# A change to a kernel

A Trainium2 kernel in raw Bass. Each change is traced through the code before it is run; then its result is given, and at the end why.

## The inputs

From the reference program:

~~~python
kernel_name = 'mk_flamingo_gated_d2_seqx_r8_0dd4af'
~~~

The reference program's inputs, by name, type and shape:

~~~text
x: float32 [16, 128, 128]
ctx_1024: float32 [16, 128, 128]
g_xattn: float32 [2]
g_ffn: float32 [2]
L0_xattn_Wk_w: float32 [128, 128]
L0_xattn_Wk_b: float32 [128]
L0_xattn_Wq_w: float32 [128, 128]
L0_xattn_Wq_b: float32 [128]
L0_xattn_Wv_w: float32 [128, 128]
L0_xattn_Wv_b: float32 [128]
L0_xattn_Wo_w: float32 [128, 128]
L0_xattn_Wo_b: float32 [128]
L0_ffn_gate_kernel: float32 [128, 8]
L0_ffn_w0_kernel: float32 [8, 128, 256]
L0_ffn_w1_kernel: float32 [8, 128, 256]
L0_ffn_wo_kernel: float32 [8, 256, 128]
L1_xattn_w_cq: float32 [128]
L1_xattn_b_cq: float32 []
L1_xattn_w_c: float32 [128]
L1_xattn_b_c: float32 []
L1_xattn_w_q: float32 [128]
L1_xattn_b_q: float32 []
L1_xattn_W_l: float32 [128, 512]
L1_xattn_b_l: float32 [128]
L1_ffn_w_gate: float32 [512, 128]
L1_ffn_w_up: float32 [512, 128]
L1_ffn_w_down: float32 [128, 512]
~~~

## The kernel

This version passes the check below. Parts that the changes do not touch are left out, as marked.

~~~python
from contextlib import ExitStack
import concourse.bass as bass
from concourse import mybir
ALU = mybir.AluOpType
ACT = mybir.ActivationFunctionType
AX = mybir.AxisListType
F32 = mybir.dt.float32
F32R = mybir.dt.float32r
BF16 = mybir.dt.bfloat16
U32 = mybir.dt.uint32
P = 128
BATCH = 16
PAIRS = BATCH // 2
TOK = 2 * P
HEADS = 16
DH = P // HEADS
HALF = P // 2
EXPERTS = 8
# ... lines 19 to 24 stand in the diff
NI = INNER // P
EPS = 1e-5
# ... lines 27 to 57 stand in the diff
    "dve.m_h": (265, 276, 289, 313, 325, 335, 345, 362, 363), "dve.logits": 272, "dve.top2": 280,
    "dve.weights": 292, "dve.weights_sum": 295, "dve.y": (299, 314, 323, 330, 339, 357, 364, 367),
    "dve.f_max": 393, "dve.f_ainv": 400, "dve.f_max_max": 409, "dve.f_q2c": 428, "dve.x3": 440,
# ... lines 61 to 66 stand in the diff
    def __init__(self, c):
        self.c = c
        self.first = c == 0
    def count(self, per_pair, k):
        return self.c * per_pair + k
    def before(self):
        return Pair(self.c - 1)
    def after(self):
        return Pair(self.c + 1) if self.c + 1 < PAIRS else None
    def rows(self):
        return slice(self.c, self.c + 1)
def order(engine):
    steps = []
    for step, at in AT.items():
# ... lines 81 to 87 stand in the diff
    if value > 0:
        eng.wait_ge(sem, value)
def build(nc, A, out):
    ctx = ExitStack()
    with ctx:
        def sb(name, shape, dt=F32):
            return ctx.enter_context(nc.sbuf_tensor(name, shape, dt))
        def bank(name, shape=(P, 512)):
            return ctx.enter_context(nc.psum_tensor(name, list(shape), F32))
        def sem(name):
            return ctx.enter_context(nc.semaphore(name))
        wqkv_raw = sb("wqkv_raw", [P, 3, P])
        wqkv_hi = sb("wqkv_hi", [P, 3, P], F32R)
        wqkv_lo = sb("wqkv_lo", [P, 3, P], F32R)
        bqk = sb("bqk", [P, 2])
        bv_row = sb("bv_row", [1, P])
        wo_t = sb("wo_t", [P, P])
        bo_row = sb("bo_row", [1, P])
        gains = sb("gains", [P, 4])
        th = sb("th", [P, 4])
        th_half = sb("th_half", [P, 1])
        w01_raw = sb("w01_raw", [P, 2, TILES * P])
        w01_hi = sb("w01_hi", [P, 2, TILES * P], F32R)
        w01_lo = sb("w01_lo", [P, 2, TILES * P], F32R)
        wdn = sb("wdn", [P, TILES, P])
        gate_raw = sb("gate_raw", [P, EXPERTS])
        gate_hi = sb("gate_hi", [P, EXPERTS], F32R)
        gate_lo = sb("gate_lo", [P, EXPERTS], F32R)
        wcq = sb("wcq", [P, 3])
        bsum3 = sb("bsum3", [P, 3])
        bsum = sb("bsum", [P, 1])
        wl = sb("wl", [P, 4, P])
        bl_all = sb("bl_all", [P, P])
        wf_raw = sb("wf_raw", [P, 3, INNER])
        wf_r = sb("wf_r", [P, 3, INNER])
        wf_t = sb("wf_t", [P, 3, INNER])
        wf_q = sb("wf_q", [P, 3, INNER], BF16)
        wabs = sb("wabs", [P, 3])
        wmean = sb("wmean", [P, 3])
        wscale = sb("wscale", [P, 3])
        cg = sb("cg", [P, 3])
        ident = sb("ident", [P, P])
        ident_bf = sb("ident_bf", [P, P], BF16)
        ones = sb("ones", [P, P])
# ... lines 132 to 136 left out
        expert_no = sb("expert_no", [P, EXPERTS])
        x_in = sb("x_in", [P, 2, P])
        x_res = sb("x_res", [P, 2, P])
        ct_in = sb("ct_in", [P, TOK])
        ct_hi = sb("ct_hi", [P, TOK], F32R)
        ct_lo = sb("ct_lo", [P, TOK], F32R)
        a_st = sb("a_st", [P, 2, 6])
        a_mv = sb("a_mv", [P, 2, 2])
        a_rs = sb("a_rs", [P, 4, 2])
        a_xn = sb("a_xn", [P, 2, P])
        a_xhi = sb("a_xhi", [P, TOK], F32R)
        a_xlo = sb("a_xlo", [P, TOK], F32R)
        qk_parts = sb("qk_parts", [P, 2, 3, TOK], BF16)
        qk_rest = sb("qk_rest", [P, 2, TOK])
        k_rows = sb("k_rows", [P, HEADS // 2, TOK], BF16)
        q_rows = sb("q_rows", [P, HEADS // 2, TOK], BF16)
        v_diag = sb("v_diag", [P, 2, HEADS // 4, 4 * VSTEP])
# ... lines 154 to 160 stand in the diff
        m_st = sb("m_st", [P, 2, 6])
# ... lines 162 to 232 left out
        ps_d = bank("ps_d")
# ... lines 234 to 240 stand in the diff
        parts_out = [sem("k_parts_out"), sem("q_parts_out")]
        rows_in = [sem("k_rows_in"), sem("q_rows_in")]
        stored = sem("stored")
# ... lines 244 to 250 stand in the diff
        s_cthi = sem("s_cthi"); s_ctlo = sem("s_ctlo")
        s_proj = [sem("s_k"), sem("s_q")]
        s_p1 = [sem("s_k1"), sem("s_q1")]
        s_rest = [sem("s_krest"), sem("s_qrest")]
        s_p2 = [sem("s_k2"), sem("s_q2")]
# ... lines 256 to 262 stand in the diff
        s_gate = sem("s_gate"); s_log = sem("s_log"); s_top = sem("s_top"); s_topi = sem("s_topi")
# ... lines 264 to 290 left out
                wait(eng, s_mh, q.count(len(DVE_TILES), DVE_TILES.index(k) + 1))
# ... lines 292 to 321 stand in the diff
                    wait(sp, s_ctlo, q.count(1, 1))
# ... lines 323 to 354 stand in the diff
                if p := due(now, "sp.load_f"):
                    wait(sp, s_fq, p.before().count(1, 1))
                    sp.dma_start(ctx_in[:], c_d[p.rows()].rearrange("o s b d -> s (o b) d")).then_inc(ld_f, 16)
# ... lines 358 to 364 left out
        def _(pool):
# ... lines 366 to 381 left out
            def rstd(p, s_mv, s_rs, mv, rs):
                pool.wait_ge(s_mv, p.count(2, 2))
                pool.tensor_tensor(rs[:, 0], mv[:, :, 1], eps_col[:], ALU.add).then_inc(s_rs, 1)
                pool.tensor_tensor(rs[:, 1], mv[:, :, 0], minus_ones[:], ALU.mult).then_inc(s_rs, 1)
                pool.wait_ge(s_rs, p.count(4, 1))
                pool.tensor_tensor(rs[:, 2], rs[:, 0], minus_half[:], ALU.pow).then_inc(s_rs, 1)
# ... lines 388 to 393 stand in the diff
                    pool.tensor_tensor(ct_lo[:], ct_in[:], ct_hi[:].bitcast(F32), ALU.subtract).then_inc(s_ctlo, 1)
                if p := due(now, "pool.a_rstd"):
                    rstd(p, s_amv, s_ars, a_mv, a_rs)
                for n in range(2):
                    if p := due(now, "pool.part3", n):
# ... lines 399 to 408 stand in the diff
                        pool.wait_ge(s_z1, p.count(len(POOL_TILES), n + 1))
                        wait(pool, s_dn, p.count(EXPERTS, k // TPE - 1))
                        pool.tensor_tensor(m_h[:, k % 4], m_u[:, k % 2], m_z1[:, n % 2],
                                           ALU.mult).then_inc(s_mhp, 1)
# ... lines 413 to 438 left out
                if p := due(now, "pool.f_prod"):
                    pool.wait_ge(s_fc2, p.count(1, 1))
                    wait(pool, s_fz, p.before().count(1, 1))
                    pool.tensor_tensor(f_prod[:], f_ct[:], f_c2q[:], ALU.mult).then_inc(s_fpr, 1)
# ... lines 443 to 448 stand in the diff
                                           ALU.mult).then_inc(s_attn, 1)
        @block.scalar
        def _(act):
            act.preload_act_table(ACT.Exp)
# ... lines 453 to 466 stand in the diff
                    act.activation(ct_hi[:], ct_in[:], ACT.Copy).then_inc(s_cthi, 1)
                if p := due(now, "act.a_xhi"):
# ... lines 469 to 478 stand in the diff
# ... lines 479 to 498 left out
# ... lines 499 to 512 stand in the diff
                        wait(act, s_mu, p.count(TILES, k - 1))
# ... lines 514 to 544 left out
                if p := due(now, "act.top_exp"):
                    act.wait_ge(s_tdf, p.count(1, 1))
                    wait(act, s_tp, p.before().count(5, 5))
# ... lines 548 to 553 stand in the diff
                    act.activation(f_ctq[:], ps_f[:, 0:TOK], ACT.Identity, scale=wcq[:, 0:1],
                                   bias=wcq[:, 1:2]).then_inc(s_fcq, 1)
# ... lines 556 to 582 left out
                if p := due(now, "act.f_c2q"):
# ... lines 584 to 586 left out
# ... lines 587 to 592 stand in the diff
# ... lines 593 to 624 left out
        def _(pe):
            def split_product(dst, hi_w, lo_w, hi_x, lo_x, start=True):
                pe.matmul(dst, hi_w, hi_x, start=start, stop=False)
                pe.matmul(dst, lo_w, hi_x, start=False, stop=False)
                return pe.matmul(dst, hi_w, lo_x, start=False, stop=True)
# ... lines 630 to 636 left out
            for now in order("pe"):
                for u in range(4):
                    if p := due(now, "pe.scores", u):
# ... lines 640 to 646 stand in the diff
                                r = slice(hq * HALF, hq * HALF + 6 * DH)
                                last = pe.matmul(ps_sc[:, hq, hp * HALF:(hp + 1) * HALF],
# ... lines 649 to 652 left out
                if p := due(now, "pe.m_xt"):
                    wait(pe, s_y, p.before().count(2 * EXPERTS, 2 * EXPERTS))
                    pe.wait_ge(s_mxn, p.count(2, 2))
                    for b in range(2):
                        last = pe.transpose(ps_d[:, b * P:(b + 1) * P], m_xn[:, b], ident[:])
                    last.then_inc(s_mxt, 1)
# ... lines 659 to 666 stand in the diff
                                             m_xlo[:, s], gate_hi[:], gate_lo[:])
                    last.then_inc(s_gate, 1)
                if p := due(now, "pe.a_xt"):
                    if p.first:
# ... lines 671 to 677 stand in the diff
                if p := due(now, "pe.kq", 0):
# ... lines 679 to 694 stand in the diff
                    if p.first:
                        pe.wait_ge(w_out, 80)
                    for b in range(2):
                        s = slice(b * P, (b + 1) * P)
                        pe.matmul(ps_a[:, s], ones[0:1], bv_row[:], start=True, stop=False)
                        last = split_product(ps_a[:, s], ct_hi[:, s], ct_lo[:, s], wqkv_hi[:, 2], wqkv_lo[:, 2],
                                             start=False)
                    last.then_inc(s_v, 1)
                if p := due(now, "pe.f_ct"):
# ... lines 704 to 747 left out
                if p := due(now, "pe.g_qt"):
                    pe.wait_ge(s_gq, p.count(1, 1))
                    wait(pe, s_o, p.before().count(2, 2))
                    for b in range(2):
                        last = pe.transpose(ps_g[:, b * HALF:(b + 1) * HALF].bitcast(BF16), g_q[:, b], ident_bf[:])
                    last.then_inc(s_gqt, 1)
                for u in range(4):
# ... lines 755 to 760 stand in the diff
                                             wf_q[:, n, c0:c0 + 256], start=True, stop=True)
                        last.then_inc(s_gu, 1)
# ... lines 763 to 793 left out
                for n in range(EXPERTS):
                    if p := due(now, "pe.down", n):
# ... lines 796 to 802 left out
                        for b in range(2):
                            for k in range(TPE):
                                m = TPE * n + k
                                last = pe.matmul(ps_d[:, b * P:(b + 1) * P], m_h[:, m % 4, b * P:(b + 1) * P],
                                                 wdn[:, m], start=(k == 0), stop=(k == TPE - 1))
                        last.then_inc(s_dn, 1)
                for k in range(TILES):
# ... lines 810 to 815 stand in the diff
# ... lines 816 to 819 left out
                        for n in range(2):
                            w = slice(k * P, (k + 1) * P)
                            last = split_product(ps_z[k % 2][:, n * TOK:(n + 1) * TOK], w01_hi[:, n, w],
                                                 w01_lo[:, n, w], m_xhi[:], m_xlo[:])
# ... lines 824 to 866 stand in the diff
                    dve.bn_stats(st[:, b], x[:, b]).then_inc(s_st, 1)
                for b in range(2):
# ... lines 869 to 874 stand in the diff
# ... lines 875 to 883 left out
                for u in range(4):
# ... lines 885 to 890 left out
                    if p := due(now, "dve.head_shift", u):
                        sc = ps_sc[:].rearrange("p a (h k) -> p (a h) k", k=HALF)
                        dve.wait_ge(s_hmax, p.count(4, u + 1))
                        wait(dve, s_exp, p.count(4, u - 1))
# ... lines 895 to 911 stand in the diff
                                      ALU.subtract).then_inc(s_mxlo, 1)
# ... lines 913 to 965 left out
                if p := due(now, "dve.weights_sum"):
                    dve.wait_ge(s_w12, p.count(4, 4))
                    wait(dve, s_y, p.before().count(2 * EXPERTS, 2 * EXPERTS))
                    dve.tensor_tensor(weights[:], w_first[:], w_second[:], ALU.add).then_inc(s_w, 1)
                for b in range(2):
# ... lines 971 to 976 stand in the diff
                if p := due(now, "dve.a_xlo"):
# ... lines 978 to 980 left out
                for n in range(2):
                    if p := due(now, "dve.part_rest", n):
                        dve.wait_ge(s_p1[n], p.count(1, 1))
# ... lines 984 to 991 stand in the diff
                    dve.tensor_reduce(f_nmax[:], ps_f[:, 0:TOK].rearrange("p (b q) -> p b q", b=2), AX.X, ALU.max,
# ... lines 993 to 1080 left out
    half = HEADS // 2
# ... lines 1082 to 1106 left out
~~~

## The check

Each version is built for the chip and then run in the instruction-level simulator with its race detector on. The run must end, and the outputs must be finite and agree with the reference within bounds. A version can fail by a data race, a semaphore race, a deadlock, NaN or inf, wrong values, a read of memory that it has not written, or a refusal by the build. The simulator fills memory that was never written with NaN and refuses most reads of bytes that still belong to an earlier tile.

## Change 1, to the kernel above

~~~diff
--- before.py
+++ after.py
@@ -19,6 +19,8 @@
 HID = 256
 TILES = EXPERTS * HID // P
 TPE = HID // P
+HALF_W = TILES * P // 2
+SUM_DVE = {0: (1, 3)}
 POOL_TILES = (1, 3, 5, 7, 9, 11, 13)
 DVE_TILES = tuple(k for k in range(TILES) if k not in POOL_TILES)
 INNER = 512
@@ -27,31 +29,32 @@
 ROUND = 1.5 * 2.0 ** 23
 QUAD = P // 4
 VSTEP = QUAD + DH
+PART_SLOTS = ((slice(0, 3), slice(3, 5), slice(5, 6)), (slice(1, 6, 2), slice(0, 5, 4), slice(2, 3)))
 SLOTS = 112
 AT = {
-    "sp.load_a": 0, "sp.store_parts": (27, 31), "sp.fetch_rows": (45, 106), "sp.load_res": 124,
+    "sp.load_a": 0, "sp.store_parts": (25, 26, 27, 29, 30, 31), "sp.fetch_rows": (45, 106), "sp.load_res": 124,
     "sp.load_f": 355, "sp.store": 553,
-    "pool.a_rstd": 30, "pool.ct_lo": 45, "pool.part3": (65, 68),
-    "pool.head_norm": (147, 178, 217, 224),
+    "pool.a_rstd": 30, "pool.ct_lo": 20, "pool.part3": (65, 68),
+    "pool.head_sum": (124, 168, 195, 208), "pool.head_norm": (147, 178, 217, 224),
     "pool.m_rstd": 255, "pool.m_h": (283, 293, 317, 327, 331, 345, 351), "pool.top_probs": 291,
     "pool.y_res": 380, "pool.f_rstd": 391, "pool.f_prod": 434,
     "pool.g_rstd": 453,
-    "act.a_norm": 31, "act.ct_hi": 40, "act.a_xhi": 44,
-    "act.part1": (47, 69), "act.part2": (53, 71), "act.head_exp": (114, 125, 168, 193), "act.v_diag": 146,
+    "act.a_norm": 31, "act.ct_hi": 12, "act.a_xhi": 44,
+    "act.part1": (34, 69), "act.part2": (42, 71), "act.head_exp": (114, 125, 168, 193), "act.v_diag": 138,
     "act.o_t": (202, 229), "act.m_norm": 259, "act.m_xhi": 262,
     "act.m_tanh": (267, 269, 272, 289, 294, 299, 310, 322, 327, 328, 330, 331, 335, 339, 352, 354),
     "act.top_exp": 292, "act.f_norm": 382, "act.f_ct": 390,
     "act.f_exp": 408, "act.f_an": 410, "act.f_at": 415, "act.f_exp_max": 424, "act.f_c2q": 429, "act.f_w4": 437,
     "act.g_norm": 449, "act.g_r": 458, "act.g_qt": 467,
     "act.g_tanh": (473, 487, 497, 521), "act.g_pr": (524, 540), "act.g_pq": (528, 544), "act.g_pt": (539, 547),
-    "pe.a_xt": 14, "pe.kq": (25, 37), "pe.scores": (90, 105, 124, 150), "pe.v": 121,
+    "pe.a_xt": 26, "pe.kq": (10, 37), "pe.scores": (90, 105, 124, 150), "pe.v": 121,
     "pe.weighted_v": (159, 167, 212, 218), "pe.out": (177, 221), "pe.m_xt": 237,
     "pe.up": (241, 242, 250, 260, 264, 269, 273, 280, 301, 306, 309, 312, 317, 322, 334, 335), "pe.gate": 243,
     "pe.down": (265, 283, 303, 308, 313, 332, 340, 346), "pe.f_ct": 365, "pe.f_scores": 375, "pe.f_at": 390,
     "pe.f_c2q": 396, "pe.f_z": 419, "pe.g_qt": 448, "pe.g_up": (456, 463, 475, 490), "pe.g_pt": (505, 526),
     "pe.g_down": (509, 529),
     "dve.a_stats": 4, "dve.m_stats": 246, "dve.f_stats": 369, "dve.g_stats": 441,
-    "dve.a_xlo": 40, "dve.part_rest": (49, 60), "dve.head_max": (116, 125, 144, 173),
+    "dve.a_xlo": 50, "dve.part_rest": (36, 60), "dve.head_max": (116, 125, 144, 173),
     "dve.head_shift": (118, 127, 147, 179), "dve.head_sum": (134, 166, 208, 216), "dve.head_inv": (135, 167, 209, 217), "dve.x1": (214, 244),
     "dve.m_xlo": 258,
     "dve.m_u": (263, 270, 274, 283, 286, 294, 312, 317, 322, 327, 332, 336, 341, 352, 360, 361),
@@ -61,6 +64,13 @@
     "dve.g_amax": 455, "dve.g_clamp": 459, "dve.g_scales": 462, "dve.g_q": 470, "dve.g_u": (477, 484, 499, 517),
     "dve.g_p": (478, 493, 501, 520), "dve.g_pmax": (495, 527), "dve.g_pclamp": (506, 528),
     "dve.g_pscales": (511, 533), "dve.out": (539, 542),
+}
+ONCE = {
+    "sp.w_moe": 3, "sp.w_out": 4, "sp.w_fin": 46, "sp.w_ffn": 47, "sp.w_late": 107,
+    "act.qkv_hi": 1, "act.w_hi": (60, 61, 62, 63), "act.gate_hi": 64, "act.th": 65,
+    "pool.w_lo": (69, 70), "pe.w_total": 38,
+    "dve.qkv_scale": 1, "dve.qkv_lo": 2, "dve.w_lo": (61, 62), "dve.gate_lo": 63, "dve.w_small": 64, "dve.w_abs": 65,
+    "dve.w_scale": 66, "dve.w_round": (67, 68, 69), "dve.w_clip": (70, 71),
 }
 START = tuple(SLOTS * c for c in range(PAIRS))
 class Pair:
@@ -81,7 +91,14 @@
         if step.startswith(engine + "."):
             for n, offset in enumerate(at if isinstance(at, tuple) else (at,)):
                 steps += [(START[c] + offset, step, n, c) for c in range(PAIRS)]
+    for step, at in ONCE.items():
+        if step.startswith(engine + "."):
+            for n, offset in enumerate(at if isinstance(at, tuple) else (at,)):
+                steps.append((offset, step, n, 0))
     return [(step, n, c) for _, step, n, c in sorted(steps)]
+def sums(c, u, dve):
+    before = [(a, b) for a in range(PAIRS) for b in range(4) if (a, b) < (c, u) and (b in SUM_DVE.get(a, ())) == dve]
+    return len(before) + 1
 def due(now, step, n=0):
     return Pair(now[2]) if now[0] == step and now[1] == n else None
 def wait(eng, sem, value):
@@ -154,7 +171,7 @@
         head_max = sb("head_max", [P, 2, HALF])
         shifted = sb("shifted", [P, 2, HEADS, HALF])
         attn = sb("attn", [P, 2, HEADS, P])
-        head_sum = sb("head_sum", [P, 2, HALF])
+        tree = sb("tree", [P, 2, 15, HALF])
         head_inv = sb("head_inv", [P, 2, HALF])
         o_t = sb("o_t", [P, 2, P])
         x1 = sb("x1", [P, 2, P])
@@ -234,7 +251,7 @@
         ps_a = bank("ps_a")
         ps_f = bank("ps_f")
         ps_g = bank("ps_g")
-        parts_dram = nc.dram_tensor("parts_dram", (2, PAIRS, P, 3, TOK), BF16, kind="Internal").ap()
+        rows_dram = nc.dram_tensor("rows_dram", (2, PAIRS, 6, P, TOK), BF16, kind="Internal").ap()
         w_attn = sem("w_attn"); w_out = sem("w_out"); w_moe = sem("w_moe"); w_late = sem("w_late")
         w_fin = sem("w_fin"); w_ffn = sem("w_ffn")
         ld_a = sem("ld_a"); ld_res = sem("ld_res"); ld_f = sem("ld_f")
@@ -244,7 +261,7 @@
         c_id = sem("c_id"); c_misc = sem("c_misc"); c_th = sem("c_th"); c_thh = sem("c_thh")
         c_zero = sem("c_zero")
         c_wq = sem("c_wq"); c_hi = sem("c_hi"); c_lo = sem("c_lo"); c_thbo = sem("c_thbo")
-        c_mhi = sem("c_mhi"); c_mlo = sem("c_mlo"); c_mlo1 = sem("c_mlo1"); c_bs = sem("c_bs")
+        c_hi0 = sem("c_hi0"); c_hi1 = sem("c_hi1"); c_ghi = sem("c_ghi"); c_glo = sem("c_glo"); c_mlo = sem("c_mlo"); c_mlo1 = sem("c_mlo1"); c_bs = sem("c_bs")
         c_abs = sem("c_abs"); c_tot = sem("c_tot"); c_wm = sem("c_wm"); c_wr = sem("c_wr")
         s_ast = sem("s_ast"); s_amv = sem("s_amv"); s_ars = sem("s_ars"); s_axn = sem("s_axn")
         s_axt = sem("s_axt"); s_axhi = sem("s_axhi"); s_axlo = sem("s_axlo")
@@ -256,7 +273,7 @@
         s_p3 = [sem("s_k3"), sem("s_q3")]
         s_v = sem("s_v"); s_vd = sem("s_vd")
         s_score = sem("s_score"); s_hmax = sem("s_hmax"); s_shift = sem("s_shift"); s_exp = sem("s_exp")
-        s_hsum = sem("s_hsum"); s_hinv = sem("s_hinv"); s_attn = sem("s_attn")
+        s_tree = sem("s_tree"); s_hsum = sem("s_hsum"); s_hinv = sem("s_hinv"); s_attn = sem("s_attn")
         s_pv = sem("s_pv"); s_ot = sem("s_ot"); s_res = sem("s_res"); s_x1 = sem("s_x1")
         s_mst = sem("s_mst"); s_mmv = sem("s_mmv"); s_mrs = sem("s_mrs"); s_mxn = sem("s_mxn")
         s_mxt = sem("s_mxt"); s_mxhi = sem("s_mxhi"); s_mxlo = sem("s_mxlo")
@@ -292,30 +309,35 @@
         block = ctx.enter_context(nc.Block())
         @block.sync
         def _(sp):
-            def last_weights():
-                sp.dma_start(wdn[:], A["wdn"].rearrange("n (t p) e -> p (n t) e", p=P)).then_inc(w_late, 16)
-                sp.dma_start(wl[:], A["wl"].rearrange("(k d) o -> d k o", d=P)).then_inc(w_late, 16)
-            def later_weights():
-                sp.dma_start(w01_raw[:, 0].rearrange("e (n h) -> e n h", n=EXPERTS),
-                             A["w0"].rearrange("n e h -> e n h")).then_inc(w_moe, 16)
-                sp.dma_start(w01_raw[:, 1].rearrange("e (n h) -> e n h", n=EXPERTS),
-                              A["w1"].rearrange("n e h -> e n h")).then_inc(w_moe, 16)
-                sp.dma_start(gate_raw[:], A["gate"]).then_inc(w_moe, 16)
-                sp.dma_start(gains[:, 0:2], A["g_xattn"].partition_broadcast(P)).then_inc(w_out, 16)
-                sp.dma_start(gains[:, 2:4], A["g_ffn"].partition_broadcast(P)).then_inc(w_out, 16)
-                sp.dma_start(bo_row[:], A["bo"].partition_broadcast(1)).then_inc(w_out, 16)
-                sp.dma_start(bv_row[:], A["bv"].partition_broadcast(1)).then_inc(w_out, 16)
-                sp.dma_start(wo_t[:], A["wo"]).then_inc(w_out, 16)
-                for i, src in enumerate(("w_cq", "w_q", "w_c")):
-                    sp.dma_start(wcq[:, i:i + 1], A[src]).then_inc(w_fin, 16)
-                for i, src in enumerate(("b_cq", "b_q", "b_c")):
-                    sp.dma_start(bsum3[:, i:i + 1], A[src].partition_broadcast(P)).then_inc(w_fin, 16)
-                sp.dma_start(bl_all[:], A["bl"].partition_broadcast(P)).then_inc(w_fin, 16)
-                sp.dma_start(wf_raw[:, 0], A["wg"]).then_inc(w_ffn, 16)
-                sp.dma_start(wf_raw[:, 1], A["wu"]).then_inc(w_ffn, 16)
-                sp.dma_start(wf_raw[:, 2].rearrange("p (k o) -> p k o", k=NI),
-                              A["wd"].rearrange("(k p) o -> p k o", p=P)).then_inc(w_ffn, 16)
             for now in order("sp"):
+                if due(now, "sp.w_moe"):
+                    sp.wait_ge(w_attn, 80)
+                    sp.wait_ge(ld_a, 32)
+                    sp.dma_start(w01_raw[:, 0].rearrange("e (n h) -> e n h", n=EXPERTS),
+                                 A["w0"].rearrange("n e h -> e n h")).then_inc(w_moe, 16)
+                    sp.dma_start(w01_raw[:, 1].rearrange("e (n h) -> e n h", n=EXPERTS),
+                                 A["w1"].rearrange("n e h -> e n h")).then_inc(w_moe, 16)
+                    sp.dma_start(gate_raw[:], A["gate"]).then_inc(w_moe, 16)
+                if due(now, "sp.w_out"):
+                    sp.dma_start(gains[:, 0:2], A["g_xattn"].partition_broadcast(P)).then_inc(w_out, 16)
+                    sp.dma_start(gains[:, 2:4], A["g_ffn"].partition_broadcast(P)).then_inc(w_out, 16)
+                    sp.dma_start(bo_row[:], A["bo"].partition_broadcast(1)).then_inc(w_out, 16)
+                    sp.dma_start(bv_row[:], A["bv"].partition_broadcast(1)).then_inc(w_out, 16)
+                    sp.dma_start(wo_t[:], A["wo"]).then_inc(w_out, 16)
+                if due(now, "sp.w_fin"):
+                    for i, src in enumerate(("w_cq", "w_q", "w_c")):
+                        sp.dma_start(wcq[:, i:i + 1], A[src]).then_inc(w_fin, 16)
+                    for i, src in enumerate(("b_cq", "b_q", "b_c")):
+                        sp.dma_start(bsum3[:, i:i + 1], A[src].partition_broadcast(P)).then_inc(w_fin, 16)
+                    sp.dma_start(bl_all[:], A["bl"].partition_broadcast(P)).then_inc(w_fin, 16)
+                if due(now, "sp.w_ffn"):
+                    sp.dma_start(wf_raw[:, 0], A["wg"]).then_inc(w_ffn, 16)
+                    sp.dma_start(wf_raw[:, 1], A["wu"]).then_inc(w_ffn, 16)
+                    sp.dma_start(wf_raw[:, 2].rearrange("p (k o) -> p k o", k=NI),
+                                 A["wd"].rearrange("(k p) o -> p k o", p=P)).then_inc(w_ffn, 16)
+                if due(now, "sp.w_late"):
+                    sp.dma_start(wdn[:], A["wdn"].rearrange("n (t p) e -> p (n t) e", p=P)).then_inc(w_late, 16)
+                    sp.dma_start(wl[:], A["wl"].rearrange("(k d) o -> d k o", d=P)).then_inc(w_late, 16)
                 if p := due(now, "sp.load_a"):
                     q = p.before()
                     wait(sp, s_axn, q.count(2, 2))
@@ -323,32 +345,22 @@
                     sp.dma_start(x_in[:], x_d[p.rows()].rearrange("o s b d -> s (o b) d")).then_inc(ld_a, 16)
                     sp.dma_start(ct_in[:].rearrange("d (b s) -> d b s", b=2),
                                  ct_d[p.rows()].rearrange("o d b s -> d (o b) s")).then_inc(ld_a, 16)
-                    if p.first:
-                        sp.wait_ge(w_attn, 80)
-                        later_weights()
                 for n in range(2):
-                    if p := due(now, "sp.store_parts", n):
-                        sp.wait_ge(s_p3[n], p.count(1, 1))
-                        sp.dma_start(parts_dram[n][p.rows()].rearrange("o c r t -> c (o r) t"),
-                                     qk_parts[:, n]).then_inc(parts_out[n], 16)
+                    for r, done in enumerate((s_p1[n], s_p2[n], s_p3[n])):
+                        if p := due(now, "sp.store_parts", 3 * n + r):
+                            sp.wait_ge(done, p.count(1, 1))
+                            at = PART_SLOTS[n][r]
+                            dst = rows_dram[n, p.c, at].rearrange("s c t -> c s t")
+                            src = qk_parts[:, n, r].unsqueeze(1).to_broadcast([P, dst.shape[1], TOK])
+                            sp.dma_start(dst, src).then_inc(parts_out[n], 16)
                 for n, rows in enumerate((k_rows, q_rows)):
                     if p := due(now, "sp.fetch_rows", n):
-                        sp.wait_ge(parts_out[n], p.count(16, 16))
+                        sp.wait_ge(parts_out[n], p.count(48, 48))
                         wait(sp, s_score, p.before().count(4, 4))
-                        at = 0
-                        for a, reps in enumerate((3, 2, 1)):
-                            for hq in range(2):
-                                lo = hq * HALF + at * DH
-                                parts = slice(a, a + 1) if n == 0 else slice(0, reps)
-                                src = parts_dram[n][p.rows(), hq * HALF:(hq + 1) * HALF, parts, :]
-                                src = src.rearrange("o (j h) r t -> (o r) j h t", h=HEADS // 2)
-                                if n == 0 and reps > 1:
-                                    src = src.to_broadcast([reps, DH, HEADS // 2, TOK])
-                                sp.dma_start(rows[lo:lo + reps * DH, :, :],
-                                             src).then_inc(rows_in[n], 16)
-                            at += reps
-                        if p.first and n == 1:
-                            last_weights()
+                        for hq in range(2):
+                            src = rows_dram[n, p.c, :, hq * HALF:(hq + 1) * HALF]
+                            sp.dma_start(rows[hq * HALF:hq * HALF + 6 * DH],
+                                         src.rearrange("s (j h) t -> j s h t", h=HEADS // 2)).then_inc(rows_in[n], 16)
                 if p := due(now, "sp.load_res"):
                     wait(sp, s_x1, p.before().count(2, 2))
                     sp.dma_start(x_res[:], x_d[p.rows()].rearrange("o s b d -> s (o b) d")).then_inc(ld_res, 16)
@@ -388,6 +400,12 @@
                 pool.wait_ge(s_rs, p.count(4, 3))
                 pool.tensor_tensor(rs[:, 3], rs[:, 2], rs[:, 1], ALU.mult).then_inc(s_rs, 1)
             for now in order("pool"):
+                for n in range(2):
+                    if due(now, "pool.w_lo", n):
+                        half = slice(n * HALF_W, (n + 1) * HALF_W)
+                        pool.wait_ge(c_hi1, n + 1)
+                        pool.tensor_tensor(w01_lo[:, 1, half], w01_raw[:, 1, half], w01_hi[:, 1, half].bitcast(F32),
+                                           ALU.subtract).then_inc(c_mlo1, 1)
                 if p := due(now, "pool.ct_lo"):
                     pool.wait_ge(s_cthi, p.count(1, 1))
                     wait(pool, s_v, p.before().count(1, 1))
@@ -399,10 +417,6 @@
                         pool.wait_ge(s_p2[n], p.count(1, 1))
                         pool.tensor_tensor(qk_parts[:, n, 2], qk_rest[:, n], qk_parts[:, n, 1],
                                            ALU.subtract).then_inc(s_p3[n], 1)
-                        if p.first and n == 1:
-                            pool.wait_ge(c_mhi, 2)
-                            pool.tensor_tensor(w01_lo[:, 1], w01_raw[:, 1], w01_hi[:, 1].bitcast(F32),
-                                               ALU.subtract).then_inc(c_mlo1, 1)
                 for n, k in enumerate(POOL_TILES):
                     if p := due(now, "pool.m_h", n):
                         pool.wait_ge(s_mu, p.count(TILES, k + 1))
@@ -443,6 +457,18 @@
                 for u in range(4):
                     b, k0 = u // 2, HALF * (u % 2)
                     e = attn[:, b, :, k0:k0 + HALF]
+                    if (p := due(now, "pool.head_sum", u)) and u not in SUM_DVE.get(p.c, ()):
+                        pool.wait_ge(s_exp, p.count(4, u + 1))
+                        wait(pool, s_hinv, p.count(4, u - 1))
+                        src, at, n = e, 0, HEADS // 2
+                        lvl = 0
+                        while n:
+                            lvl += 1
+                            dst = tree[:, u % 2, at:at + n, :]
+                            pool.tensor_tensor(dst, src[:, 0:n, :], src[:, n:2 * n, :], ALU.add).then_inc(s_tree, 1)
+                            if n > 1:
+                                pool.wait_ge(s_tree, 4 * sums(p.c, u, False) - 4 + lvl)
+                            src, at, n = dst, at + n, n // 2
                     if p := due(now, "pool.head_norm", u):
                         pool.wait_ge(s_hinv, p.count(4, u + 1))
                         pool.tensor_tensor(e, e, head_inv[:, u % 2].unsqueeze(1).to_broadcast([P, HEADS, HALF]),
@@ -453,14 +479,23 @@
             for src, dst in (("wk", wqkv_raw[:, 1]), ("wq", wqkv_raw[:, 0]), ("wv", wqkv_raw[:, 2]),
                              ("bk", bqk[:, 1:2]), ("bq", bqk[:, 0:1])):
                 act.dma_start(dst, A[src]).then_inc(w_attn, 16)
-            def first_weights():
-                act.wait_ge(w_moe, 48)
-                for n in range(2):
-                    act.activation(w01_hi[:, n], w01_raw[:, n], ACT.Copy).then_inc(c_mhi, 1)
-                act.activation(gate_hi[:], gate_raw[:], ACT.Copy).then_inc(c_mhi, 1)
-                act.wait_ge(w_out, 80)
-                act.activation(th[:], gains[:], ACT.Tanh).then_inc(c_th, 1)
             for now in order("act"):
+                if due(now, "act.qkv_hi"):
+                    act.wait_ge(c_wq, 1)
+                    act.wait_ge(w_attn, 80)
+                    act.activation(wqkv_hi[:], wqkv_raw[:], ACT.Copy).then_inc(c_hi, 1)
+                for k in range(4):
+                    if due(now, "act.w_hi", k):
+                        n, half = k % 2, slice((k // 2) * HALF_W, (k // 2 + 1) * HALF_W)
+                        act.wait_ge(w_moe, 48)
+                        act.activation(w01_hi[:, n, half], w01_raw[:, n, half],
+                                       ACT.Copy).then_inc(c_hi1 if n else c_hi0, 1)
+                if due(now, "act.gate_hi"):
+                    act.wait_ge(w_moe, 48)
+                    act.activation(gate_hi[:], gate_raw[:], ACT.Copy).then_inc(c_ghi, 1)
+                if due(now, "act.th"):
+                    act.wait_ge(w_out, 80)
+                    act.activation(th[:], gains[:], ACT.Tanh).then_inc(c_th, 1)
                 if p := due(now, "act.ct_hi"):
                     act.wait_ge(ld_a, p.count(32, 32))
                     wait(act, s_v, p.before().count(1, 1))
@@ -469,10 +504,6 @@
                     act.wait_ge(s_axt, p.count(1, 1))
                     act.activation(a_xhi[:], ps_a[:, 0:TOK], ACT.Copy).then_inc(s_axhi, 1)
                 if p := due(now, "act.a_norm"):
-                    if p.first:
-                        act.wait_ge(c_wq, 1)
-                        act.wait_ge(w_attn, 80)
-                        act.activation(wqkv_hi[:], wqkv_raw[:], ACT.Copy).then_inc(c_hi, 1)
                     wait(act, s_axt, p.before().count(1, 1))
                     act.wait_ge(s_ars, p.count(4, 4))
                     for b in range(2):
@@ -499,14 +530,12 @@
                 for n in range(2):
                     if p := due(now, "act.part1", n):
                         act.wait_ge(s_proj[n], p.count(1, 1))
-                        wait(act, parts_out[n], p.before().count(16, 16))
+                        wait(act, parts_out[n], p.before().count(48, 48))
                         act.activation(qk_parts[:, n, 0], ps_a[:, 0:TOK], ACT.Identity,
                                        bias=bqk[:, 1 - n:2 - n]).then_inc(s_p1[n], 1)
                     if p := due(now, "act.part2", n):
                         act.wait_ge(s_rest[n], p.count(1, 1))
                         act.activation(qk_parts[:, n, 1], qk_rest[:, n], ACT.Copy).then_inc(s_p2[n], 1)
-                        if p.first and n == 1:
-                            first_weights()
                 for k in range(TILES):
                     if p := due(now, "act.m_tanh", k):
                         act.wait_ge(s_z, p.count(TILES, k + 1))
@@ -548,6 +577,8 @@
                     act.activation(texp[:], tdiff[:], ACT.Exp).then_inc(s_texp, 1)
                 if p := due(now, "act.f_ct"):
                     act.wait_ge(s_fct, p.count(1, 1))
+                    if p.first:
+                        act.wait_ge(w_fin, 112)
                     wait(act, s_fz, p.before().count(1, 1))
                     act.activation(f_ct[:], ps_f[:, 0:TOK], ACT.Copy).then_inc(s_fcs, 1)
                     wait(act, s_fs, p.before().count(1, 1))
@@ -587,6 +618,8 @@
                     act.activation(f_c2q[:], ps_f[:, 0:TOK], ACT.Copy).then_inc(s_fc2, 1)
                 if p := due(now, "act.f_w4"):
                     act.wait_ge(s_fq2, p.count(1, 1))
+                    if p.first:
+                        act.wait_ge(w_late, 32)
                     wait(act, s_fz, p.before().count(1, 1))
                     for b in range(2):
                         act.activation(f_w4[:, b], wl[:, 3], ACT.Identity,
@@ -640,7 +673,7 @@
                         b, k0 = u // 2, HALF * (u % 2)
                         if u == 0:
                             for n in range(2):
-                                pe.wait_ge(rows_in[n], p.count(96, 96))
+                                pe.wait_ge(rows_in[n], p.count(32, 32))
                         wait(pe, s_shift, p.count(4, u))
                         for hp in range(HEADS // 2):
                             for hq in range(2):
@@ -659,8 +692,7 @@
                 if p := due(now, "pe.gate"):
                     pe.wait_ge(s_mxlo, p.count(1, 1))
                     if p.first:
-                        pe.wait_ge(c_mlo, 2)
-                        pe.wait_ge(c_mlo1, 1)
+                        pe.wait_ge(c_glo, 1)
                     for b in range(2):
                         s = slice(b * P, (b + 1) * P)
                         last = split_product(ps_d[:, b * EXPERTS:(b + 1) * EXPERTS], m_xhi[:, s],
@@ -671,7 +703,7 @@
                         pe.wait_ge(c_id, 2)
                         pe.wait_ge(c_misc, 8)
                     pe.wait_ge(s_axn, p.count(2, 2))
-                    wait(pe, s_vd, p.before().count(2, 2))
+                    pe.wait_ge(s_rest[0], p.count(1, 1))
                     for b in range(2):
                         last = pe.transpose(ps_a[:, b * P:(b + 1) * P], a_xn[:, b], ident[:])
                     last.then_inc(s_axt, 1)
@@ -679,16 +711,17 @@
                     if p.first:
                         pe.wait_ge(c_lo, 1)
                     pe.wait_ge(s_ctlo, p.count(1, 1))
-                    pe.wait_ge(s_axlo, p.count(1, 1))
+                    wait(pe, s_vd, p.before().count(2, 2))
                     split_product(ps_a[:, 0:TOK], wqkv_hi[:, 1], wqkv_lo[:, 1], ct_hi[:], ct_lo[:]
                                   ).then_inc(s_proj[0], 1)
                 if p := due(now, "pe.kq", 1):
-                    pe.wait_ge(s_rest[0], p.count(1, 1))
+                    pe.wait_ge(s_axlo, p.count(1, 1))
                     split_product(ps_a[:, 0:TOK], wqkv_hi[:, 0], wqkv_lo[:, 0], a_xhi[:], a_xlo[:]
                                   ).then_inc(s_proj[1], 1)
-                    if p.first:
-                        pe.wait_ge(c_abs, 1)
-                        pe.matmul(ps_g[:, 0:3], ones[:], wabs[:], start=True, stop=True).then_inc(c_tot, 1)
+                if due(now, "pe.w_total"):
+                    pe.wait_ge(c_misc, 8)
+                    pe.wait_ge(c_abs, 1)
+                    pe.matmul(ps_g[:, 0:3], ones[:], wabs[:], start=True, stop=True).then_inc(c_tot, 1)
                 if p := due(now, "pe.v"):
                     pe.wait_ge(s_rest[1], p.count(1, 1))
                     wait(pe, s_x1, p.before().count(2, 2))
@@ -755,6 +788,8 @@
                     if p := due(now, "pe.g_up", u):
                         b, c0 = u // 2, 256 * (u % 2)
                         pe.wait_ge(s_gqs, p.count(1, 1))
+                        if p.first and u == 0:
+                            pe.wait_ge(c_wr, 5)
                         wait(pe, s_gp, p.count(4, u))
                         for n in range(2):
                             last = pe.matmul(ps_g[:, 256 * n:256 * (n + 1)], g_qt[:, b * P:(b + 1) * P],
@@ -810,6 +845,11 @@
                     if p := due(now, "pe.up", k):
                         if k == 0:
                             pe.wait_ge(s_mxlo, p.count(1, 1))
+                        if p.first and k in (0, TILES // 2):
+                            half = 1 if k else 0
+                            pe.wait_ge(c_hi0, half + 1)
+                            pe.wait_ge(c_mlo, half + 1)
+                            pe.wait_ge(c_mlo1, half + 1)
                         wait(pe, s_mu, p.count(TILES, k - 1))
                         r = (k - 2) % TILES
                         q = p.before() if k < 2 else p
@@ -824,43 +864,6 @@
                         last.then_inc(s_z, 1)
         @block.vector
         def _(dve):
-            inv = float(DH) ** -0.5
-            dve.wait_ge(w_attn, 80)
-            dve.tensor_scalar(wqkv_raw[:, 0], wqkv_raw[:, 0], inv, None, ALU.mult).then_inc(c_wq, 1)
-            dve.tensor_scalar(bqk[:, 0:1], bqk[:, 0:1], inv, None, ALU.mult).then_inc(c_wq, 1)
-            dve.wait_ge(c_hi, 1)
-            dve.tensor_tensor(wqkv_lo[:], wqkv_raw[:], wqkv_hi[:].bitcast(F32), ALU.subtract).then_inc(c_lo, 1)
-            def first_weights():
-                dve.wait_ge(c_mhi, 1)
-                dve.tensor_tensor(w01_lo[:, 0], w01_raw[:, 0], w01_hi[:, 0].bitcast(F32),
-                                  ALU.subtract).then_inc(c_mlo, 1)
-                dve.wait_ge(c_mhi, 3)
-                dve.tensor_tensor(gate_lo[:], gate_raw[:], gate_hi[:].bitcast(F32), ALU.subtract).then_inc(c_mlo, 1)
-                dve.wait_ge(c_th, 1)
-                dve.tensor_scalar(th_half[:], th[:, 2:3], 0.5, None, ALU.mult).then_inc(c_thh, 1)
-                dve.wait_ge(w_fin, 112)
-                dve.tensor_scalar(bl_all[:], bl_all[:], th[:, 1:2], None, ALU.mult).then_inc(c_thbo, 1)
-                dve.tensor_reduce(bsum[:], bsum3[:], AX.X, ALU.add).then_inc(c_bs, 1)
-                dve.wait_ge(w_ffn, 48)
-                dve.tensor_reduce(wabs[:], wf_raw[:], AX.X, ALU.add, apply_absolute_value=True).then_inc(c_abs, 1)
-                dve.wait_ge(c_tot, 1)
-                dve.tensor_scalar(wmean[:], ps_g[:, 0:3], 1.0 / (P * INNER), 1e-5, ALU.mult,
-                                  ALU.max).then_inc(c_wm, 1)
-                dve.wait_ge(c_wm, 1)
-                dve.reciprocal(wscale[:], wmean[:]).then_inc(c_wm, 1)
-                dve.tensor_scalar(cg[:, 0:1], wmean[:, 0:1], 0.5 / 127.0, None, ALU.mult).then_inc(c_wm, 1)
-                dve.tensor_scalar(cg[:, 2:3], wmean[:, 2:3], th[:, 3:4], 1.0 / 127.0, ALU.mult,
-                                  ALU.mult).then_inc(c_wm, 1)
-                dve.wait_ge(c_wm, 3)
-                dve.tensor_scalar(cg[:, 1:2], wmean[:, 1:2], cg[:, 0:1], 1.0 / 127.0, ALU.mult,
-                                  ALU.mult).then_inc(c_wm, 1)
-                for n in range(3):
-                    dve.tensor_scalar(wf_r[:, n], wf_raw[:, n], wscale[:, n:n + 1], ROUND, ALU.mult,
-                                      ALU.add).then_inc(c_wr, 1)
-                dve.wait_ge(c_wr, 3)
-                dve.tensor_scalar(wf_t[:], wf_r[:], ROUND, 1.0, ALU.subtract, ALU.min).then_inc(c_wr, 1)
-                dve.wait_ge(c_wr, 4)
-                dve.tensor_scalar(wf_q[:], wf_t[:], -1.0, None, ALU.max).then_inc(c_wr, 1)
             def stats(p, x, st, mv, s_st, s_mv, s_rs):
                 wait(dve, s_rs, p.before().count(4, 4))
                 for b in range(2):
@@ -869,6 +872,57 @@
                     dve.wait_ge(s_st, p.count(2, b + 1))
                     dve.bn_aggr(mv[:, b], st[:, b]).then_inc(s_mv, 1)
             for now in order("dve"):
+                if due(now, "dve.qkv_scale"):
+                    inv = float(DH) ** -0.5
+                    dve.wait_ge(w_attn, 80)
+                    dve.tensor_scalar(wqkv_raw[:, 0], wqkv_raw[:, 0], inv, None, ALU.mult).then_inc(c_wq, 1)
+                    dve.tensor_scalar(bqk[:, 0:1], bqk[:, 0:1], inv, None, ALU.mult).then_inc(c_wq, 1)
+                if due(now, "dve.qkv_lo"):
+                    dve.wait_ge(c_hi, 1)
+                    dve.tensor_tensor(wqkv_lo[:], wqkv_raw[:], wqkv_hi[:].bitcast(F32), ALU.subtract).then_inc(c_lo, 1)
+                for n in range(2):
+                    if due(now, "dve.w_lo", n):
+                        half = slice(n * HALF_W, (n + 1) * HALF_W)
+                        dve.wait_ge(c_hi0, n + 1)
+                        dve.tensor_tensor(w01_lo[:, 0, half], w01_raw[:, 0, half], w01_hi[:, 0, half].bitcast(F32),
+                                          ALU.subtract).then_inc(c_mlo, 1)
+                if due(now, "dve.gate_lo"):
+                    dve.wait_ge(c_ghi, 1)
+                    dve.tensor_tensor(gate_lo[:], gate_raw[:], gate_hi[:].bitcast(F32),
+                                      ALU.subtract).then_inc(c_glo, 1)
+                if due(now, "dve.w_small"):
+                    dve.wait_ge(c_th, 1)
+                    dve.tensor_scalar(th_half[:], th[:, 2:3], 0.5, None, ALU.mult).then_inc(c_thh, 1)
+                    dve.wait_ge(w_fin, 112)
+                    dve.tensor_scalar(bl_all[:], bl_all[:], th[:, 1:2], None, ALU.mult).then_inc(c_thbo, 1)
+                    dve.tensor_reduce(bsum[:], bsum3[:], AX.X, ALU.add).then_inc(c_bs, 1)
+                if due(now, "dve.w_abs"):
+                    dve.wait_ge(w_ffn, 48)
+                    dve.tensor_reduce(wabs[:], wf_raw[:], AX.X, ALU.add, apply_absolute_value=True).then_inc(c_abs, 1)
+                if due(now, "dve.w_scale"):
+                    dve.wait_ge(c_tot, 1)
+                    dve.tensor_scalar(wmean[:], ps_g[:, 0:3], 1.0 / (P * INNER), 1e-5, ALU.mult,
+                                      ALU.max).then_inc(c_wm, 1)
+                    dve.wait_ge(c_wm, 1)
+                    dve.reciprocal(wscale[:], wmean[:]).then_inc(c_wm, 1)
+                    dve.tensor_scalar(cg[:, 0:1], wmean[:, 0:1], 0.5 / 127.0, None, ALU.mult).then_inc(c_wm, 1)
+                    dve.wait_ge(c_th, 1)
+                    dve.tensor_scalar(cg[:, 2:3], wmean[:, 2:3], th[:, 3:4], 1.0 / 127.0, ALU.mult,
+                                      ALU.mult).then_inc(c_wm, 1)
+                    dve.wait_ge(c_wm, 3)
+                    dve.tensor_scalar(cg[:, 1:2], wmean[:, 1:2], cg[:, 0:1], 1.0 / 127.0, ALU.mult,
+                                      ALU.mult).then_inc(c_wm, 1)
+                for n in range(3):
+                    if due(now, "dve.w_round", n):
+                        dve.wait_ge(c_wm, 2)
+                        dve.tensor_scalar(wf_r[:, n], wf_raw[:, n], wscale[:, n:n + 1], ROUND, ALU.mult,
+                                          ALU.add).then_inc(c_wr, 1)
+                if due(now, "dve.w_clip", 0):
+                    dve.wait_ge(c_wr, 3)
+                    dve.tensor_scalar(wf_t[:], wf_r[:], ROUND, 1.0, ALU.subtract, ALU.min).then_inc(c_wr, 1)
+                if due(now, "dve.w_clip", 1):
+                    dve.wait_ge(c_wr, 4)
+                    dve.tensor_scalar(wf_q[:], wf_t[:], -1.0, None, ALU.max).then_inc(c_wr, 1)
                 if p := due(now, "dve.a_stats"):
                     dve.wait_ge(ld_a, p.count(32, 32))
                     stats(p, x_in, a_st, a_mv, s_ast, s_amv, s_ars)
@@ -895,17 +949,20 @@
                         dve.tensor_tensor(shifted[:, u % 2], sc,
                                           head_max[:, u % 2].unsqueeze(1).to_broadcast([P, HEADS, HALF]),
                                           ALU.subtract).then_inc(s_shift, 1)
-                    if p := due(now, "dve.head_sum", u):
+                    if (p := due(now, "dve.head_sum", u)) and u in SUM_DVE.get(p.c, ()):
                         b, k0 = u // 2, HALF * (u % 2)
                         dve.wait_ge(s_exp, p.count(4, u + 1))
                         wait(dve, s_hinv, p.count(4, u - 1))
                         e = attn[:, b, :, k0:k0 + HALF]
-                        dve.tensor_reduce(head_sum[:, u % 2], e.rearrange("p h k -> p k h"), AX.X,
+                        dve.tensor_reduce(tree[:, u % 2, 14], e.rearrange("p h k -> p k h"), AX.X,
                                           ALU.add).then_inc(s_hsum, 1)
                     if p := due(now, "dve.head_inv", u):
-                        dve.wait_ge(s_hsum, p.count(4, u + 1))
+                        if u in SUM_DVE.get(p.c, ()):
+                            dve.wait_ge(s_hsum, sums(p.c, u, True))
+                        else:
+                            dve.wait_ge(s_tree, 4 * sums(p.c, u, False))
                         wait(dve, s_attn, p.count(4, u - 1))
-                        dve.reciprocal(head_inv[:, u % 2], head_sum[:, u % 2]).then_inc(s_hinv, 1)
+                        dve.reciprocal(head_inv[:, u % 2], tree[:, u % 2, 14]).then_inc(s_hinv, 1)
                 if p := due(now, "dve.m_xlo"):
                     dve.wait_ge(s_mxhi, p.count(1, 1))
                     dve.tensor_tensor(m_xlo[:], ps_d[:, 0:TOK], m_xhi[:].bitcast(F32),
@@ -971,6 +1028,8 @@
                     if p := due(now, "dve.x1", b):
                         dve.wait_ge(s_res, p.count(2, b + 1))
                         dve.wait_ge(ld_res, p.count(16, 16))
+                        if p.first:
+                            dve.wait_ge(c_th, 1)
                         wait(dve, s_y, p.before().count(2 * EXPERTS, 2))
                         dve.scalar_tensor_tensor(x1[:, b], ps_a[:, 0:P], th[:, 0:1], x_res[:, b], ALU.mult,
                                                  ALU.add).then_inc(s_x1, 1)
@@ -984,8 +1043,6 @@
                         wait(dve, s_p3[n], p.before().count(1, 1))
                         dve.scalar_tensor_tensor(qk_rest[:, n], ps_a[:, 0:TOK], bqk[:, 1 - n:2 - n],
                                                  qk_parts[:, n, 0], ALU.add, ALU.subtract).then_inc(s_rest[n], 1)
-                        if p.first and n == 1:
-                            first_weights()
                 if p := due(now, "dve.f_max"):
                     dve.wait_ge(s_fs, p.count(1, 1))
                     wait(dve, s_fa, p.before().count(2, 2))
~~~

### Trace

1. The diff, in order.
 - Constants: `HALF_W` = 16·128/2 = 1024, `SUM_DVE = {0: (1, 3)}`, `PART_SLOTS`.
 - `AT`: moved slots. `ct_hi` 12, `ct_lo` 20, `kq`[0] 10 now precede `a_xt` 26. Six `store_parts`, and a new `pool.head_sum`. `ONCE` holds the weight steps.
 - `order`, `sums`: merge `ONCE` and count tree sums.
 - `tree` [P,2,15,64] replaces `head_sum`; `rows_dram` replaces `parts_dram`; `c_mhi` is split into `c_hi0`, `c_hi1`, `c_ghi`; `c_glo` and `s_tree` are new.
 - SP: weight loads as steps, three stores and two fetches per operand (`parts_out` 48, `rows_in` 32).
 - Pool: half-width `w_lo`, the tree sum. Act: `qkv_hi`, `w_hi`, `gate_hi`, `th`, and new waits on `w_fin` and `w_late`.
 - PE: `ps_a` order changed, `w_total` separate, new waits in `up`, `gate`, `g_up`.
 - DVE: preparation split into steps, `head_inv` reads `tree[..., 14]`, `x1` waits `c_th`.

2. Slots of q and k parts. Are the six products still the same? k slots hold parts 0,0,0,1,1,2. For q, `slice(1, 6, 2)` gives slots 1,3,5 for part 0, `slice(0, 5, 4)` gives 0,4 for part 1, and slot 2 holds part 2, so q is 1,0,2,0,1,0. The pairs are (0,1),(0,0),(0,2),(1,0),(1,1),(2,0). The removed loop gave q as 0,1,2,0,1,0 with the same k, hence the same set. All six slots are written, with stride lengths 3, 2 and 1, which `dst.shape[1]` follows.

3. Row layout. The fetch `"s (j h) t -> j s h t"` gives [8,6,8,256] into 48 partitions, row j·6+s. The old row was s·8+j. Both operands use the new form, and `scores` contracts over `hq * HALF + 6 * DH`, so permuting the contraction rows alike changes nothing but the sum order. Each side holds 98304 elements. The removed code also fed a 4-D source to a 3-D destination. The zero step in the store is on the source; the Trainium skill (DMA: Bandwidth & Descriptors) allows a source to repeat and forbids only repeated destination elements.

4. `parts_out`. Can a later pair's store fill the count? Fetch k of pair c sits at SP slot 45 and fetch q at 106; the next pair's first store is at 137 on the same sequencer, so only this pair's three stores can reach 48c+48, which therefore means all landed. Act `part1` waits 48c before overwriting part 0. `part2` follows it on act, and pool `part3` follows through `s_p2`. `rows_dram` is indexed by `p.c`, so nothing there is rewritten. `rows_in`: 2 DMAs × 16 = 32, as `scores` waits.

5. `ps_a` order in one pair: `kq`[0] waits `s_vd` of the previous pair; `part1`[0] reads, then `part_rest`[0] after `s_p1`; `a_xt` waits `s_rest[0]`; `a_xhi`, then `a_xlo` after `s_axhi`; `kq`[1] waits `s_axlo`; `v` waits `s_rest[1]` and `s_x1`. Is an `out` result trampled by `kq`[0] of c? `out` of c−2 ends at slot −3, before `v` of c−1 at 9, which waits both `x1`. `out` of c−1 starts at 65, after `kq`[1] of c at 37. The waits of `out` are left out; its position relative to `kq`[1] is unchanged. No bank conflict shows.

6. Operands of the moved `kq`[0]: `ct_lo` waits `s_cthi`, so `s_ctlo` covers both halves; `c_lo` covers `wqkv_hi` through `c_hi`. The scaled `bqk[:, 0:1]` is read only at `part1`[1], which lies behind `s_proj[1]`, hence behind PE's `c_lo` wait and the earlier DVE scaling. `w_total` needs `ones` and waits `c_misc` 8.

7. Start-up cycle? PE stops at `w_total` (38) for `c_abs`. DVE `w_abs` (65) needs `w_ffn`, issued on SP at 47 after all six stores and fetch k. The last store needs `s_p3[1]`: pool 68 ← act `part2`[1] 71 ← DVE `part_rest`[1] 60 ← act `part1`[1] 69 ← `kq`[1] 37. All of these stand before the blocked points on their engines. Act 60–65 need `w_moe` and `w_out`, issued at SP 3 and 4. No cycle.

8. Tree sum. Levels write 0:8, 8:12, 12:14 and 14, four increments. The wait is 4(sums−1)+lvl, for lvl 1, 2, 3. First trip (0,0): sums=1, waits 1,2,3, end 4. (0,2): sums=2, waits 5,6,7, end 8, as units 1 and 3 go to DVE. (1,0): sums=3, end 12. Last (7,3): 2+28=30, end 120. `head_inv` waits exactly these ends, and 1 and 2 on `s_hsum` for (0,1) and (0,3). Slot reuse: `wait(pool, s_hinv, p.count(4, u - 1))` means unit u−2 was read; at (1,1) it is 4, which covers the DVE-written (0,3). All inputs are SBUF, legal for GpSimd, and each later level waits on `s_tree` for the level before it. `head_norm` overwrites `e` only after `s_hinv`.

9. Steady-state cycle? `kq`[0] of c+1 is at PE 122, after `v` at 121 and after `down`[7] of c−2 (122, sorted first). It needs pool `ct_lo` at 132 and act `v_diag` at 138. Pool 124 `head_sum` u=0 needs act 114, which needs DVE 118 and PE 90. Pool `m_h` tile 13 of c−2 at 127 needs DVE 128, behind `head_shift` u=1 at 127, which needs PE 105 and act 81. `v_diag` follows act `head_exp` u=1, needing DVE 127. `v` itself needs DVE `x1` at 132, before `head_inv` u=0 at 135. `down`[7] needs DVE `m_h` at 139, behind that `head_inv`, which needs pool 124 only. No link returns to PE 122.

10. Further on: PE `m_xt` of c−1 (125) needs act 147, after `part1`[0] of c+1 at 146, which needs PE 122. PE `a_xt` of c+1 (138) needs act `a_norm` 143 and DVE `part_rest`[0] 148; DVE 146 needs act `m_xhi` 150, fed by PE 125. PE `kq`[1] (149) needs DVE `a_xlo` 162 and act `a_xhi` 156, fed by PE 138. DVE `head_inv` u=1 (167) needs pool 168, whose earlier steps need `s_hinv` u=0 and `f_stats` at DVE 145. Pool `part3`[1] (180) needs act 183, which needs DVE 172, after 167. These close.

11. Weights. `w_hi` k=0..3 raises `c_hi0`, `c_hi1` in half order; `w_lo` waits n+1; `up` at k=0 and 8 waits 1 and 2 on `c_hi0`, `c_mlo`, `c_mlo1`, where tiles 0–7 span 0:1024. `gate` waits `c_glo`, which follows `c_ghi`. `c_wm` runs 1..5: `w_round` needs 2 (`wscale`), `cg[:, 1:2]` needs 3. `c_wr` ends at 5, the value `g_up` waits. `w_fin` 7·16=112 and `w_late` 32 match. `th` readers wait `c_th`.

12. Space: `tree` takes 7680 B against 512 B per partition. The total cannot be formed with lines left out; the printed large buffers are far below 208 KiB. Five semaphores appear and one goes.

13. Nothing reaches a failure. The riskiest new access is `kq`[0] of the next pair writing `ps_a` early, closed by `wait(pe, s_vd, p.before().count(2, 2))`; next is the strided store into `rows_dram`, closed by the 48-count wait. The left-out waits of `pe.out` are the remaining doubt. The forecast is a pass.

Verdict before the run: it passes the check (chance of passing: 83 in 100).

### Result

The version deadlocked.

~~~text
DeadlockException: Deadlock detected!
simulate(): machine quiescent with 6 timeline(s) still parked — deadlock:
  Core 0: PE waits for ACT, ACT waits for PE.
  Core 0: PE is stuck at I-3698 (EventSemaphore, just before kernel.py:795): s_gqs (Sem227) is 0 and must be >= 1. ACT I-1640 (Activation, kernel.py:636) would add 1, but comes 7 instructions after I-1629, where ACT is stuck; 7 more instructions would add to it.
  Core 0: ACT is stuck at I-1629 (Activation, kernel.py:502): s_v (Sem153) is 3 and must be >= 4. PE I-3710 (Matmult, kernel.py:662) would add 1, but comes 11 instructions after I-3698, where PE is stuck; 4 more instructions would add to it.
  Core 0: SP is stuck at I-183 (DMACopy, kernel.py:355): s_k1 (Sem145) is 4 and must be >= 5. ACT I-1653 (Activation, kernel.py:534) would add 1, but comes 16 instructions after I-1629, where ACT is stuck; 3 more instructions would add to it.
  Core 0: PL is stuck at I-623 (EventSemaphore, just before kernel.py:412): s_cthi (Sem141) is 4 and must be >= 5. ACT I-1629 (Activation, kernel.py:502) would add 1, but ACT is stuck at it; 3 more instructions would add to it.
  Core 0: DVE is stuck at I-6653 (EventSemaphore, just before kernel.py:980): s_mt (Sem185) is 30 and must be >= 31. ACT I-1635 (Activation, kernel.py:548) would add 1, but comes 4 instructions after I-1629, where ACT is stuck; 97 more instructions would add to it.
~~~

## Trying a fix

PE waits at `g_up` of pair 0 for `s_gqs` 1; ACT, at `ct_hi` of pair 4, waits for `s_v` 4, raised by `v` of pair 3. PE has `g_up`[0] at 456 and `v` at 336+121=457. ACT has `ct_hi` at 448+12=460 and `g_qt`, likely the writer of `s_gqs`, at 467. Each is blocked ahead of what the other needs. The move of `act.ct_hi` from 40 to 12 set this off: at 488 it stood behind `g_qt`. The SP, Pool and DVE waits follow from ACT. `g_up`[0] must follow `v`, yet precede `kq`[0] at 458, which waits `v_diag` at 474, behind `g_tanh`[0] at 473. At 458 the name order gives `pe.down`, `pe.g_up`, `pe.kq`. This keeps the early `ct_hi`. 457 would still sort before `pe.v`.

~~~diff
--- before.py
+++ after.py
@@ -52,5 +52,5 @@
     "pe.up": (241, 242, 250, 260, 264, 269, 273, 280, 301, 306, 309, 312, 317, 322, 334, 335), "pe.gate": 243,
     "pe.down": (265, 283, 303, 308, 313, 332, 340, 346), "pe.f_ct": 365, "pe.f_scores": 375, "pe.f_at": 390,
-    "pe.f_c2q": 396, "pe.f_z": 419, "pe.g_qt": 448, "pe.g_up": (456, 463, 475, 490), "pe.g_pt": (505, 526),
+    "pe.f_c2q": 396, "pe.f_z": 419, "pe.g_qt": 448, "pe.g_up": (458, 463, 475, 490), "pe.g_pt": (505, 526),
     "pe.g_down": (509, 529),
     "dve.a_stats": 4, "dve.m_stats": 246, "dve.f_stats": 369, "dve.g_stats": 441,
~~~

`v` of pair 3 now precedes `g_up`[0], so `ct_hi` and then `g_qt` can run, and `g_tanh`[0] is fed before `kq`[0] blocks. `g_up`[0] now also follows `down`[7] of pair 1, whose DVE `m_h` at 475 needs ACT only up to 466, so that adds no cycle. No use of `ps_g` is crossed and no count changes. What remains is a hidden cycle or race in the later `g` steps, first reached now, through waits left out. Chance of passing: 87 in 100.

The patched version passed the check.

The run confirms that nothing else blocked behind this ring and that no race shows; the patched version was not run on a chip. It cures the fault: `v` reaches its `s_v` increment first. It gives up the place of `g_up`[0] ahead of `down`[7] and `v`. The message shows that an ACT activation behind `ct_hi` raises `s_gqs`; that it is `g_qt`, and that `g_tanh`[0] needs `g_up`[0], rest on left-out lines. The tie at 458 still depends on step names.

## Why change 1 failed

Each engine runs its list in `order` and stops at the first wait that is not met. A later step that could meet it cannot overtake. The order comes from the code, and the messages show each engine parked at such a wait. Before the change, the place of `ct_hi` behind `g_qt` on ACT kept the `s_v` wait from holding up the g stage.

The Trainium skill on hangs lists unsatisfiable semaphore waits as a cause, so a chip would hang on the failing version as well (not run).

The trace in hindsight. Step 9 went wrong. It followed `kq`[0] to "pool `ct_lo` at 132 and act `v_diag` at 138" and ended "No link returns to PE 122". It skipped what `ct_lo` needs: act `ct_hi` of the next pair, at 124, whose `s_v` wait points back to PE 121. It also traced `v` only to `x1`, assuming that PE could reach 121.

In step 9's frame, `pe.g_up` of pair c−3 is at 456−336 = 120 and `act.g_qt` at 467−336 = 131. All these offsets are printed in `AT`. The same frame puts `act.g_tanh`[0] at 137, just before `v_diag`, so `g_up`[0] had to be checked against `kq`[0] as well.

Step 6 cited `s_cthi` for the operands but never tested the moved `ct_hi` reuse wait. It also says that `bqk[:, 0:1]` is read only at `part1`[1]; `part_rest`[1] reads it too through `bqk[:, 1 - n:2 - n]`, though behind `s_p1[1]`, so no fault follows from that slip. Step 10's "These close" has the same gap: the g stage of three pairs back never entered, although it shares slots with each pair from pair 3 on. Step 13's "Nothing reaches a failure" is false: it looked at the `s_vd` wait and missed the `s_v` wait.

To carry over. When a step of a software pipeline moves earlier on one engine, list the steps that it now precedes there, those of every older pair included, and check whether the step that meets its own wait depends on one of them, directly or through the order and the waits of other engines. Include the deepest stage in flight, here three to four pairs back.
